# A change to a kernel

A Trainium2 kernel in raw Bass. Each change is traced through the code before it is run; then its result is given, and at the end why.

## The inputs

From the reference program:

~~~python
kernel_name = 'mk_lm_tower_d1_tok_ids1024_r4_20980b'
~~~

The reference program's inputs, by name, type and shape:

~~~text
x: int32 [8, 2048]
L0_tok_weight: float32 [256, 50257]
L0_tok_bias: float32 [256]
L0_attn_A_log: float32 [64]
L0_attn_WB: float32 [64, 256]
L0_attn_bB: float32 [64]
L0_attn_WC: float32 [64, 256]
L0_attn_bC: float32 [64]
L0_attn_Wd: float32 [1, 256]
L0_attn_bd: float32 [1]
L0_attn_Wo: float32 [256, 64]
L0_attn_bo: float32 [256]
L0_ffn_ln1_g: float32 [256]
L0_ffn_ln1_b: float32 [256]
L0_ffn_w1: float32 [1024, 256]
L0_ffn_b1: float32 [1024]
L0_ffn_ln2_g: float32 [1024]
L0_ffn_ln2_b: float32 [1024]
L0_ffn_w2: float32 [256, 1024]
L0_ffn_b2: float32 [256]
~~~

## The kernel

This version passes the check below. Parts that the changes do not touch are left out, as marked.

~~~python
from contextlib import ExitStack
import concourse.bass as bass
from concourse import mybir
ALU = mybir.AluOpType
ACT = mybir.ActivationFunctionType
# ... lines 6 to 11 stand in the diff
KD = D // P
N = 64
HID = 1024
KH = HID // P
BATCH, SEQ = 8, 2048
TG = 512
TILES = TG // P
UT = 2 * TILES
# ... lines 20 to 22 left out
WO = D + 2
TINY = 7
# ... lines 25 to 28 left out
class Unit:
    def __init__(self, pair, k):
        self.n = pair * CHUNKS + k
        self.slot = k % CHUNKS
        self.pair = pair + k // CHUNKS
def zero(x):
    return isinstance(x, int) and x == 0
# ... lines 36 to 42 left out
def lm_tower(nc, tokens, table, tok_bias, a_log, b_bias, d_bias, proj_w, wo_t, bo, ln1_g, ln1_b, w1_t, b1, ln2_g,
             ln2_b, w2_t, b2, out):
    with ExitStack() as ctx:
        def sb(name, shape, dt=F32):
            return ctx.enter_context(nc.sbuf_tensor(name, shape, dt))
        def ps(name):
            return ctx.enter_context(nc.psum_tensor(name, [P, TG], F32))
        def sem(name):
            return ctx.enter_context(nc.semaphore(name))
        ident = sb("ident", [P, P])
        ones = sb("ones", [P, P])
        ones_row = sb("ones_row", [P, TG])
        eps_col = sb("eps_col", [P, 1])
# ... lines 56 to 61 stand in the diff
        proj = sb("proj", [P, KD, 4 * N])
        wo2 = sb("wo2", [P, D])
        t1 = sb("t1", [P, KD, HID], F16)
        t2 = sb("t2", [P, KH, WO], F16)
# ... lines 66 to 74 left out
        bb_col = sb("bb_col", [P, 1])
# ... lines 76 to 86 left out
        g2_s = sb("g2_s", [P, KH])
        g2_inv = sb("g2_inv", [P, KH])
        idx = sb("idx", [P, CHUNKS, UT], I32)
# ... lines 90 to 100 stand in the diff
        ct = sb("ct", [P, TG])
        ct2 = sb("ct2", [P, TG])
        lc = sb("lc", [P, TG])
        r0 = sb("r0", [P, TG])
        er = sb("er", [P, TG])
        rn = sb("rn", [P, TG])
        zz = sb("zz", [P, TG])
        ssum = sb("ssum", [P, 2, TG])
        G = sb("G", [P, TG])
# ... lines 110 to 112 left out
        xn2 = sb("xn2", [P, UT, D])
        x_hi = sb("x_hi", [P, 2, KD, TG], F16)
        x_lo = sb("x_lo", [P, 2, KD, TG], F16)
        gf = sb("gf", [P, KH, TG])
        sq = sb("sq", [P, KH, TG])
        sq4 = sb("sq4", [P, KH // 2, TG])
# ... lines 119 to 125 stand in the diff
        s_var = sb("s_var", [P, TILES])
# ... lines 127 to 133 stand in the diff
        wide = sq[:, 0:2, :].rearrange("p a b -> p (a b)").rearrange("p (k n) -> p k n", k=KH)
        wide2 = sq[:, 2:4, :].rearrange("p a b -> p (a b)").rearrange("p (k n) -> p k n", k=KH)
        T = [ps("T0"), ps("T1")]
        H = [ps("H0"), ps("H1")]
        O = [ps("O0"), ps("O1")]
        X = [ps("X0"), ps("X1")]
# ... lines 140 to 149 left out
        bias_ps = sem("bias_ps")
        h_ready = sem("h_ready")
# ... lines 152 to 165 stand in the diff
        dsum_done = sem("dsum_done")
        dA_done = sem("dA_done")
# ... lines 168 to 174 left out
        z_done = sem("z_done")
        ssum_done = sem("ssum_done")
        g_done = sem("g_done")
        y_ps = sem("y_ps")
        h2_done = sem("h2_done")
# ... lines 180 to 184 left out
        end_added = sem("end_added")
        x2_ps = sem("x2_ps")
        x_hi_done = sem("x_hi_done")
        x_lo_done = sem("x_lo_done")
        hid_ps = sem("hid_ps")
        gelu_done = sem("gelu_done")
        sq_done = sem("sq_done")
# ... lines 192 to 194 left out
        o_ps = sem("o_ps")
        po_done = sem("po_done")
        sq_ps = sem("sq_ps")
        tiny = sem("tiny")
        s_rs_done = sem("s_rs_done")
        fin_q = sem("fin_q")
        out_done = sem("out_done")
# ... lines 202 to 208 left out
        def _(sp):
            def load_idx(v):
                if not zero(v.pair):
                    sp.wait_ge(gathered[v.slot], v.pair * (16 * UT))
                sp.dma_start(idx[:, v.slot, :], tokens[bass.ds(v.pair * CHUNKS + v.slot, 1), :, :].rearrange(
                    "a p t -> (a p) t")).then_inc(idx_in[v.slot], 16)
            def store(v, g):
                sp.wait_ge(out_done, v.n * UT + (g + 1) * TILES)
                dst = out[bass.ds(v.pair * 2 + g, 1), v.slot * TG:(v.slot + 1) * TG, :].rearrange(
                    "a (t p) d -> p (a t) d", p=P)
                sp.dma_start(dst, E[:, v.slot, g * TILES:(g + 1) * TILES, :]).then_inc(stored[v.slot], 16)
# ... lines 220 to 239 left out
        def _(pool):
# ... lines 241 to 246 left out
            def gather(v):
                pool.wait_ge(idx_in[v.slot], (v.pair + 1) * 16)
                if not zero(v.pair):
                    pool.wait_ge(stored[v.slot], v.pair * 32)
                pool.sem_inc(held_p, 1)
                for t in range(UT):
                    nc.gpsimd.indirect_dma_start(
                        out=E[:, v.slot, t, :], out_offset=None, in_=table,
                        in_offset=bass.IndirectOffsetOnAxis(ap=idx[:, v.slot, t:t + 1], axis=0),
                    ).then_inc(gathered[v.slot], 16)
            def add_row(v, row):
                return nc.gpsimd.tensor_tensor(E[:, v.slot, :, :], E[:, v.slot, :, :],
                                               row[:, :].unsqueeze(1).broadcast_to([P, UT, D]), ALU.add)
            def embed(v):
# ... lines 261 to 274 stand in the diff
                nc.gpsimd.tensor_scalar(rs2[:, :], mv2[:, :, 1], 1.0 + LN_EPS, LN_EPS * LN_EPS, ALU.mult,
                                        ALU.add).then_inc(rs2_sum, 1)
                pool.wait_ge(rs2_sum, v.n + 1)
                nc.gpsimd.tensor_tensor(rs2[:, :], rs2[:, :], half[:, :], ALU.pow).then_inc(rs2_done, 1)
            def add_end(v):
# ... lines 280 to 286 stand in the diff
                pool.wait_ge(sq_sum, n * 3 + 2)
                if not zero(n):
                    pool.wait_ge(sq_ps, n)
                nc.gpsimd.tensor_tensor(sq1[:, :], sq4[:, 0, :], sq4[:, 1, :], ALU.add).then_inc(sq_sum, 1)
            def root_hidden(n):
                pool.wait_ge(tiny, n * TINY + 5)
                nc.gpsimd.tensor_tensor(s_rs[:, :], s_var[:, :], half[:, 0:TILES], ALU.pow).then_inc(s_rs_done, 1)
            for c in range(3):
                gather(Unit(0, c))
            pool.wait_ge(pool_const, 4)
# ... lines 297 to 343 stand in the diff
                nc.scalar.activation(xa[:, :], xa[:, :], ACT.Exp, scale=-1.0).then_inc(xa_done, 1)
                act.wait_ge(xa_done, v.n * 3 + 2)
                nc.scalar.activation(xa[:, :], xa[:, :], ACT.Ln, bias=1.0).then_inc(xa_done, 1)
            def decay_part(v):
                act.wait_ge(delta_done, v.n + 1)
                if not zero(v.n):
                    act.wait_ge(v_done, v.n)
                nc.scalar.activation(dA[:, :], delta[:, :], ACT.Exp, scale=a_neg[:, :]).then_inc(dA_done, 1)
                act.wait_ge(dsum_done, v.n + 1)
                if not zero(v.n):
                    act.wait_ge(er_done, v.n)
                nc.scalar.activation(ct[:, :], dsum[:, v.slot % 2, 0:TG], ACT.Exp, scale=a_neg[:, :]).then_inc(ct_done, 1)
                act.wait_ge(ct_done, v.n + 1)
                nc.scalar.activation(lc[:, :], ct[:, :], ACT.Ln, bias=eps_col[:, :]).then_inc(lc_done, 1)
                act.wait_ge(lc_done, v.n + 1)
                if not zero(v.n):
                    act.wait_ge(rn_done, v.n)
                nc.scalar.activation(r0[:, :], lc[:, :], ACT.Exp, scale=-1.0).then_inc(r0_done, 1)
                if not zero(v.n):
                    act.wait_ge(g_done, v.n)
                nc.scalar.activation(ct2[:, :], ct[:, :], ACT.Square).then_inc(ct2_done, 1)
            def high_x(v, g):
                n = v.n * 2 + g
                act.wait_ge(x2_ps, n + 1)
                if not zero(v.n):
                    act.wait_ge(hid_ps, (n - 1) * KH)
# ... lines 370 to 398 stand in the diff
            act.wait_ge(prep_a, 1)
# ... lines 400 to 425 stand in the diff
        @block.vector
        def _(dve):
            steps = [0]
            def link(ins):
                steps[0] += 1
                ins.then_inc(prep_v, 1)
                dve.wait_ge(prep_v, steps[0])
# ... lines 433 to 464 left out
            link(nc.vector.tensor_scalar(a_neg[:, :], a_neg[:, :], -1.0, None, ALU.mult))
            link(nc.vector.tensor_scalar(a_inv[:, :], a_neg[:, :], EPS, -1.0, ALU.add, ALU.mult))
            link(nc.vector.reciprocal(a_inv[:, :], a_inv[:, :]))
            dve.wait_ge(bias_ps, 1)
            link(nc.vector.scalar_tensor_tensor(b1_eff[:, :], T[0][:, 0:KH], wscale[:, 0:1], b1_col[:, :], ALU.mult,
                                                ALU.add))
# ... lines 471 to 476 stand in the diff
                for t in range(UT):
                    last = nc.vector.bn_stats(st[:, t, :], E[:, v.slot, t, :])
                last.then_inc(st_done, 1)
                dve.wait_ge(st_done, v.n + 1)
                dve.sem_inc(held_v, 1)
                for t in range(UT):
                    last = nc.vector.bn_aggr(mv[:, t, :], st[:, t, :])
                last.then_inc(mv_done, 1)
            def normalise(v, dst, mv, rs, done):
                for t in range(UT):
                    last = nc.vector.tensor_scalar(dst[:, t, :], E[:, v.slot, t, :], mv[:, t, 0:1], rs[:, t:t + 1],
                                                   ALU.subtract, ALU.mult)
                    if t % TILES == TILES - 1:
# ... lines 490 to 508 stand in the diff
                    dve.wait_ge(dA_done, v.n)
                nc.vector.scalar_tensor_tensor(delta[:, :], xb[:, :], 0.0, xa[:, :], ALU.max, ALU.add).then_inc(delta_done, 1)
                if not zero(v.n):
                    dve.wait_ge(ct_done, v.n)
                if v.slot == 0:
                    nc.vector.memset(dsum[:, b, 0:1], 0.0).then_inc(carry_done, 1)
                else:
                    dve.wait_ge(dsum_done, v.n)
                    nc.vector.tensor_copy(dsum[:, b, 0:1], dsum[:, 1 - b, TG:TG + 1]).then_inc(carry_done, 1)
                dve.wait_ge(delta_done, v.n + 1)
# ... lines 519 to 536 stand in the diff
                                             ssum[:, 1 - b, TG - 1:TG] if v.slot else 0.0,
                                             ALU.mult, ALU.add).then_inc(ssum_done, 1)
                dve.wait_ge(ssum_done, v.n + 1)
                dve.wait_ge(ct2_done, v.n + 1)
                if not zero(v.n):
# ... lines 542 to 553 stand in the diff
            def normalise2(v):
                dve.wait_ge(rs2_done, v.n + 1)
                if not zero(v.n):
                    dve.wait_ge(x2_ps, v.n * 2)
                normalise(v, xn2, mv2, rs2, xn2_done)
            def low_x(v, g):
                n = v.n * 2 + g
                if not zero(v.n):
                    dve.wait_ge(hid_ps, (n - 1) * KH)
                for k in range(KD):
                    dve.wait_ge(x_hi_done, n * 2 + (k + 1))
                    nc.vector.scalar_tensor_tensor(x_lo[:, g, k, :], T[k][:, :], g1_s[:, k:k + 1], x_hi[:, g, k, :],
                                                   ALU.mult, ALU.subtract).then_inc(x_lo_done, 1)
# ... lines 567 to 575 stand in the diff
                step(n, 4, nc.vector.scalar_tensor_tensor(s_var[:, :], SQ_PS, 1.0 / HID, s_msq[:, :], ALU.mult,
                                                          ALU.subtract))
                step(n, 5, nc.vector.tensor_scalar(s_var[:, :], s_var[:, :], 0.0, LN_EPS, ALU.max, ALU.add))
            def hidden_scales(n):
                dve.wait_ge(s_rs_done, n + 1)
# ... lines 581 to 648 stand in the diff
            pe.wait_ge(prep_v, ABSUM_STEPS)
            nc.tensor.matmul(X[0][:, 0:2], ones[:, :], absum[:, :], start=True, stop=True).then_inc(abs_ps, 1)
            pe.wait_ge(prep_v, WIDE_STEPS)
            for m in range(KH):
                for k in range(KD):
                    nc.tensor.matmul(T[0][:, m:m + 1], w1_f[:, k, m * P:(m + 1) * P], b1n_col[:, k:k + 1],
                                     start=(k == 0), stop=(k == KD - 1))
            for w, x in ((wide, X[0]), (wide2, X[1])):
                for k in range(KH):
# ... lines 658 to 712 stand in the diff
                for t in range(TILES):
# ... lines 714 to 720 stand in the diff
                for m in range(KH):
                    if not (zero(n) and m < 2):
                        pe.wait_ge(gelu_done, n * KH + (m - 1))
                    for k in range(KD):
                        for x in (x_hi, x_lo):
# ... lines 726 to 731 stand in the diff
                    pe.wait_ge(tiny, n * TINY - 3)
                for t in range(TILES):
                    if not (zero(n) and t < 2):
                        pe.wait_ge(po_done, n * TILES + (t - 1))
                    for k in range(KH):
                        if t == 0:
                            pe.wait_ge(u_done, n * KH + (k + 1))
                        for x in (u_hi, u_lo):
# ... lines 740 to 778 stand in the diff
    import numpy as np
    import concourse.bacc as bacc
# ... lines 781 to 813 left out
~~~

## The check

Each version is built for the chip and then run in the instruction-level simulator with its race detector on. The run must end, and the outputs must be finite and agree with the reference within bounds. A version can fail by a data race, a semaphore race, a deadlock, NaN or inf, wrong values, a read of memory that it has not written, or a refusal by the build. The simulator fills memory that was never written with NaN and refuses most reads of bytes that still belong to an earlier tile.

## Change 1, to the kernel above

~~~diff
--- before.py
+++ after.py
@@ -6,6 +6,7 @@
 AX = mybir.AxisListType
 F32 = mybir.dt.float32
 F16 = mybir.dt.float16
+BF16 = mybir.dt.bfloat16
 I32 = mybir.dt.int32
 P = 128
 D = 256
@@ -56,6 +57,10 @@
         half = sb("half", [P, UT])
         tok_bias_b = sb("tok_bias_b", [P, D])
         bo_b = sb("bo_b", [P, D])
+        ones_bf = sb("ones_bf", [P, P], BF16)
+        bo_parts = sb("bo_parts", [P, 2, D], BF16)
+        bo_hi = sb("bo_hi", [P, D], BF16)
+        bo_rest = sb("bo_rest", [P, D])
         b2_b = sb("b2_b", [P, D])
         end_bias_b = sb("end_bias_b", [P, D])
         colsum_b = sb("colsum_b", [P, D])
@@ -90,11 +95,14 @@
         E = sb("E", [P, CHUNKS, UT, D])
         st1 = sb("st1", [P, UT, 6])
         mv1 = sb("mv1", [P, UT, 2])
+        nm1 = sb("nm1", [P, UT])
+        nb1 = sb("nb1", [P, UT])
         rs1 = sb("rs1", [P, UT])
         xn = sb("xn", [P, UT, D])
         xnT = sb("xnT", [P, KD, 2, TG])
         xb = sb("xb", [P, TG])
         xa = sb("xa", [P, TG])
+        bt = sb("bt", [P, 2, TG])
         delta = sb("delta", [P, TG])
         dsum = sb("dsum", [P, 2, TG + 1])
         dA = sb("dA", [P, TG])
@@ -119,7 +127,7 @@
         sq1 = sb("sq1", [P, TG])
         u_hi = sb("u_hi", [P, 2, KH, TG], F16)
         u_lo = sb("u_lo", [P, 2, KH, TG], F16)
-        po = sb("po", [P, TILES, WO])
+        po = sb("po", [P, 2, TILES, WO])
         s_sum = sb("s_sum", [P, TILES])
         s_mean = sb("s_mean", [P, TILES])
         s_msq = sb("s_msq", [P, TILES])
@@ -127,7 +135,6 @@
         s_rs = sb("s_rs", [P, TILES])
         s_alpha = sb("s_alpha", [P, TILES])
         s_beta = sb("s_beta", [P, TILES])
-        fin = sb("fin", [P, 2, D])
         w1_f, w2_f = [u_lo[:, g, :, :].rearrange("p a b -> p (a b)").bitcast(F32).rearrange("p (k n) -> p k n", k=k)
                       for g, k in ((0, KD), (1, KH))]
         scratch = gf[:, 0:4, :].rearrange("p a b -> p (a b)")
@@ -152,14 +159,15 @@
         st1_done = sem("st1_done")
         mv1_done = sem("mv1_done")
         rs1_sum = sem("rs1_sum")
+        nm1_done = sem("nm1_done")
         rs1_done = sem("rs1_done")
+        nb1_done = sem("nb1_done")
         xn_done = sem("xn_done")
-        bo_added = sem("bo_added")
         xt_ps = sem("xt_ps")
-        xt_a = sem("xt_a")
-        xt_v = sem("xt_v")
+        xt_done = sem("xt_done")
         proj_ps = sem("proj_ps")
         xb_done = sem("xb_done")
+        bt_done = sem("bt_done")
         xa_done = sem("xa_done")
         delta_done = sem("delta_done")
         carry_done = sem("carry_done")
@@ -261,14 +269,16 @@
                 pool.wait_ge(gathered[v.slot], (v.pair + 1) * (16 * UT))
                 add_row(v, tok_bias_b).then_inc(h_ready, 1)
             def norm1(v):
+                if not zero(v.n):
+                    pool.wait_ge(xn_done, v.n * 2)
                 pool.wait_ge(mv1_done, v.n + 1)
                 pool.sem_inc(held_p, 1)
                 nc.gpsimd.tensor_scalar(rs1[:, :], mv1[:, :, 1], 1.0, LN_EPS, ALU.mult, ALU.add).then_inc(rs1_sum, 1)
                 pool.wait_ge(rs1_sum, v.n + 1)
                 nc.gpsimd.tensor_tensor(rs1[:, :], rs1[:, :], half[:, :], ALU.pow).then_inc(rs1_done, 1)
-            def add_bo(v):
-                pool.wait_ge(xn_done, v.n * 2 + 2)
-                add_row(v, bo_b).then_inc(bo_added, 1)
+                pool.wait_ge(nm1_done, v.n + 1)
+                pool.wait_ge(rs1_done, v.n + 1)
+                nc.gpsimd.tensor_tensor(nb1[:, :], nm1[:, :], rs1[:, :], ALU.mult).then_inc(nb1_done, 1)
             def norm2(v):
                 pool.wait_ge(mv2_done, v.n + 1)
                 pool.sem_inc(held_p, 1)
@@ -280,7 +290,7 @@
                 pool.wait_ge(xn2_done, v.n * 2 + 2)
                 add_row(v, end_bias_b).then_inc(end_added, 1)
             def sum_squares(n):
-                pool.wait_ge(sq_done, n * KH + KH)
+                pool.wait_ge(sq_done, n * 4 + 4)
                 nc.gpsimd.tensor_tensor(sq4[:, :, :], sq[:, 0:4, :], sq[:, 4:8, :], ALU.add).then_inc(sq_sum, 1)
                 pool.wait_ge(sq_sum, n * 3 + 1)
                 nc.gpsimd.tensor_tensor(sq4[:, 0:2, :], sq4[:, 0:2, :], sq4[:, 2:4, :], ALU.add).then_inc(sq_sum, 1)
@@ -297,47 +307,60 @@
             pool.wait_ge(small_in, SMALL)
             embed(Unit(0, 0))
             norm1(Unit(0, 0))
-            add_bo(Unit(0, 0))
             embed(Unit(0, 1))
+            norm1(Unit(0, 1))
+            embed(Unit(0, 2))
+            norm1(Unit(0, 2))
             norm2(Unit(0, 0))
             add_end(Unit(0, 0))
-            norm1(Unit(0, 1))
-            add_bo(Unit(0, 1))
             def stage(pair, k, left):
                 n = Unit(pair, k).n
                 if not zero(n):
                     root_hidden(n * 2 - 1)
-                if left >= 2:
-                    embed(Unit(pair, k + 2))
                 sum_squares(n * 2)
                 if left >= 3:
                     gather(Unit(pair, k + 3))
-                if left >= 2:
-                    norm1(Unit(pair, k + 2))
                 root_hidden(n * 2)
                 if left >= 1:
                     norm2(Unit(pair, k + 1))
+                if left >= 3:
+                    embed(Unit(pair, k + 3))
                 sum_squares(n * 2 + 1)
+                if left >= 3:
+                    norm1(Unit(pair, k + 3))
                 if left >= 1:
                     add_end(Unit(pair, k + 1))
-                if left >= 2:
-                    add_bo(Unit(pair, k + 2))
             schedule(pool, stage)
             root_hidden(UNITS * 2 - 1)
         @block.scalar
         def _(act):
-            def copy_xt(v):
-                for h in range(2):
-                    act.wait_ge(xt_ps, v.n * 2 + (h + 1))
-                    if not zero(v.n):
-                        act.wait_ge(proj_ps, v.n)
-                    nc.scalar.copy(xnT[:, 0, h, :], T[0][:, :]).then_inc(xt_a, 1)
-            def softplus_part(v):
+            def normalise1(v, h):
+                act.wait_ge(nb1_done, v.n + 1)
+                if not zero(v.n):
+                    act.wait_ge(xt_ps, v.n * 2)
+                for t in range(h * TILES, (h + 1) * TILES):
+                    last = nc.scalar.activation(xn[:, t, :], E[:, v.slot, t, :], ACT.Identity, scale=rs1[:, t:t + 1],
+                                                bias=nb1[:, t:t + 1])
+                    if t % TILES == TILES - 1:
+                        last.then_inc(xn_done, 1)
+            def copy_xt(v, h):
+                act.wait_ge(xt_ps, v.n * 2 + (h + 1))
+                if not zero(v.n):
+                    act.wait_ge(proj_ps, v.n)
+                nc.scalar.copy(xnT[:, 0, h, :], T[0][:, :])
+                nc.scalar.copy(xnT[:, 1, h, :], T[1][:, :]).then_inc(xt_done, 1)
+            def projected(v):
+                b = v.slot % 2
                 act.wait_ge(proj_ps, v.n + 1)
                 if not zero(v.n):
                     act.wait_ge(delta_done, v.n)
                 nc.scalar.activation(xb[0:N, :], X[0][N:P, :], ACT.Identity, bias=bd_col[N:P, :]).then_inc(xb_done, 1)
                 nc.scalar.activation(xb[N:P, :], X[1][0:N, :], ACT.Identity, bias=bd_col[0:N, :]).then_inc(xb_done, 1)
+                if not (isinstance(v.n, int) and v.n < 2):
+                    act.wait_ge(z_done, v.n - 1)
+                nc.scalar.activation(bt[0:N, b, :], X[0][0:N, :], ACT.Identity, bias=bb_col[0:N, :]).then_inc(bt_done, 1)
+                nc.scalar.activation(bt[N:P, b, :], X[1][N:P, :], ACT.Identity, bias=bb_col[N:P, :]).then_inc(bt_done, 1)
+            def softplus_part(v):
                 act.wait_ge(xb_done, v.n * 2 + 2)
                 nc.scalar.activation(xa[:, :], xb[:, :], ACT.Abs).then_inc(xa_done, 1)
                 act.wait_ge(xa_done, v.n * 3 + 1)
@@ -370,29 +393,32 @@
                 for k in range(KD):
                     nc.scalar.activation(x_hi[:, g, k, :], T[k][:, :], ACT.Identity,
                                          scale=g1_s[:, k:k + 1]).then_inc(x_hi_done, 1)
-            def gelu(v, g):
+            def gelu(v, g, between={}):
                 n = v.n * 2 + g
                 def square(m):
-                    act.wait_ge(gelu_done, n * KH + (m + 1))
-                    nc.scalar.activation(sq[:, m, :], gf[:, m, :], ACT.Square).then_inc(sq_done, 1)
+                    act.wait_ge(gelu_done, n * KH + (m + 2))
+                    nc.scalar.activation(sq[:, m:m + 2, :], gf[:, m:m + 2, :], ACT.Square).then_inc(sq_done, 1)
                 for m in range(KH):
                     act.wait_ge(hid_ps, n * KH + (m + 1))
                     if not zero(n):
                         act.wait_ge(u_done, n * KH + (m + 1 - KH))
-                        act.wait_ge(sq_done, n * KH + (m + 1 - KH))
+                        if m % 2 == 0:
+                            act.wait_ge(sq_done, n * 4 + (m // 2 - 3))
                     nc.scalar.activation(gf[:, m, :], H[m % 2][:, :], ACT.Gelu, scale=gelu_scale[:, :],
                                          bias=b1_eff[:, m:m + 1]).then_inc(gelu_done, 1)
-                    if m == 0 and not zero(n):
+                    if m == 1 and not zero(n):
                         act.wait_ge(sq_sum, n * 3 - 2)
-                    if m:
-                        square(m - 1)
-                square(KH - 1)
+                    if m % 2 == 0 and m:
+                        square(m - 2)
+                    if m in between:
+                        between[m]()
+                square(KH - 2)
             def copy_out(v, g, t):
                 n = v.n * 2 + g
                 act.wait_ge(o_ps, n * TILES + (t + 1))
-                if not zero(n):
-                    act.wait_ge(out_done, n * TILES + (t + 1 - TILES))
-                nc.scalar.copy(po[:, t, :], O[t % 2][:, 0:WO]).then_inc(po_done, 1)
+                if not zero(v.n):
+                    act.wait_ge(out_done, (n - 2) * TILES + (t + 1))
+                nc.scalar.copy(po[:, g, t, :], O[t % 2][:, 0:WO]).then_inc(po_done, 1)
             nc.scalar.preload_act_table_set("natural_log_exp_and_others")
             act.wait_ge(small_in, SMALL)
             nc.scalar.activation(a_soft[:, :], a_col[:, :], ACT.Abs).then_inc(prep_a, 1)
@@ -400,26 +426,42 @@
             nc.scalar.activation(a_soft[:, :], a_soft[:, :], ACT.Exp, scale=-1.0).then_inc(prep_a, 1)
             act.wait_ge(prep_a, 2)
             nc.scalar.activation(a_soft[:, :], a_soft[:, :], ACT.Ln, bias=1.0).then_inc(prep_a, 1)
-            copy_xt(Unit(0, 0))
-            softplus_part(Unit(0, 0))
-            decay_part(Unit(0, 0))
+            first, second = Unit(0, 0), Unit(0, 1)
+            normalise1(first, 0)
+            normalise1(first, 1)
+            copy_xt(first, 0)
+            copy_xt(first, 1)
+            projected(first)
+            softplus_part(first)
+            decay_part(first)
+            normalise1(second, 0)
+            normalise1(second, 1)
+            copy_xt(second, 0)
+            copy_xt(second, 1)
+            projected(second)
+            softplus_part(second)
+            high_x(first, 0)
             def stage(pair, k, left):
-                u, after = Unit(pair, k), Unit(pair, k + 1)
-                high_x(u, 0)
-                if left >= 1:
-                    copy_xt(after)
-                gelu(u, 0)
+                u, after, then = Unit(pair, k), Unit(pair, k + 1), Unit(pair, k + 2)
+                gelu(u, 0, {
+                    1: lambda: normalise1(then, 0),
+                    2: lambda: normalise1(then, 1),
+                    3: lambda: copy_xt(then, 0),
+                    5: lambda: copy_xt(then, 1)} if left >= 2 else {})
+                high_x(u, 1)
+                if left >= 2:
+                    projected(then)
                 if left >= 1:
                     nc.scalar.preload_act_table_set("natural_log_exp_and_others")
-                    softplus_part(after)
+                    decay_part(after)
                 copy_out(u, 0, 0)
-                copy_out(u, 0, 1)
+                if left >= 2:
+                    softplus_part(then)
+                for t in range(1, TILES):
+                    copy_out(u, 0, t)
+                gelu(u, 1)
                 if left >= 1:
-                    decay_part(after)
-                copy_out(u, 0, 2)
-                copy_out(u, 0, 3)
-                high_x(u, 1)
-                gelu(u, 1)
+                    high_x(after, 0)
                 for t in range(TILES):
                     copy_out(u, 1, t)
             schedule(act, stage)
@@ -471,6 +513,18 @@
             link(nc.vector.tensor_copy(colsum_b[:, :], X[0][:, 0:D]))
             link(nc.vector.scalar_tensor_tensor(end_bias_b[:, :], X[1][:, 0:D], wscale[:, 1:2], b2_b[:, :], ALU.mult,
                                                 ALU.add))
+            link(nc.vector.memset(ones_bf[:, :], 1.0))
+            link(nc.vector.memset(bo_parts[:, :, :], 0.0))
+            for q in (0, 32, 64):
+                row = bo_parts[q:q + 1, 0, :]
+                link(nc.vector.tensor_copy(row, bo_b[q:q + 1, :] if q == 0 else bo_rest[q:q + 1, :]))
+                link(nc.vector.tensor_copy(bo_parts[q:q + 1, 1, :], row))
+                if q == 0:
+                    link(nc.vector.tensor_copy(bo_hi[:, :], bo_b[:, :]))
+                    link(nc.vector.tensor_tensor(bo_rest[:, :], bo_b[:, :], bo_hi[:, :], ALU.subtract))
+                if q == 32:
+                    link(nc.vector.tensor_copy(bo_hi[:, :], bo_rest[:, :]))
+                    link(nc.vector.tensor_tensor(bo_rest[:, :], bo_rest[:, :], bo_hi[:, :], ALU.subtract))
             assert steps[0] == PREP_STEPS
             dve.wait_ge(pool_const, 4)
             def stats(v, st, mv, st_done, mv_done):
@@ -490,19 +544,12 @@
                         last.then_inc(done, 1)
             def stats1(v):
                 dve.wait_ge(h_ready, v.n + 1)
+                if not zero(v.n):
+                    dve.wait_ge(nb1_done, v.n)
                 stats(v, st1, mv1, st1_done, mv1_done)
-            def normalise1(v):
-                dve.wait_ge(rs1_done, v.n + 1)
-                if not zero(v.n):
-                    dve.wait_ge(xt_ps, v.n * 2)
-                normalise(v, xn, mv1, rs1, xn_done)
-            def copy_xt(v):
-                for h in range(2):
-                    dve.wait_ge(xt_ps, v.n * 2 + (h + 1))
-                    if not zero(v.n):
-                        dve.wait_ge(proj_ps, v.n)
-                    nc.vector.tensor_copy(xnT[:, 1, h, :], T[1][:, :]).then_inc(xt_v, 1)
-            def recurrence(v):
+                dve.wait_ge(mv1_done, v.n + 1)
+                nc.vector.tensor_scalar(nm1[:, :], mv1[:, :, 0], -1.0, None, ALU.mult).then_inc(nm1_done, 1)
+            def step_sums(v):
                 b = v.slot % 2
                 dve.wait_ge(xa_done, v.n * 3 + 3)
                 if not zero(v.n):
@@ -519,18 +566,19 @@
                 dve.wait_ge(carry_done, v.n + 1)
                 nc.vector.tensor_tensor_scan(dsum[:, b, 1:TG + 1], ones_row[:, :], delta[:, :], dsum[:, b, 0:1],
                                              ALU.mult, ALU.add).then_inc(dsum_done, 1)
+            def recurrence(v):
+                b = v.slot % 2
                 dve.wait_ge(r0_done, v.n + 1)
                 nc.vector.scalar_tensor_tensor(er[:, :], ct[:, :], EPS, r0[:, :], ALU.add, ALU.mult).then_inc(er_done, 1)
                 dve.wait_ge(er_done, v.n + 1)
                 nc.vector.scalar_tensor_tensor(rn[:, :], er[:, :], -2.0, r0[:, :], ALU.add, ALU.mult).then_inc(rn_done, 1)
                 dve.wait_ge(rn_done, v.n + 1)
+                dve.wait_ge(dA_done, v.n + 1)
                 nc.vector.scalar_tensor_tensor(zz[:, :], dA[:, :], -1.0, rn[:, :], ALU.add, ALU.mult).then_inc(v_done, 1)
                 dve.wait_ge(v_done, v.n + 1)
-                nc.vector.scalar_tensor_tensor(zz[0:N, :], X[0][0:N, :], bb_col[0:N, :], zz[0:N, :], ALU.add,
-                                               ALU.mult).then_inc(z_done, 1)
-                nc.vector.scalar_tensor_tensor(zz[N:P, :], X[1][N:P, :], bb_col[N:P, :], zz[N:P, :], ALU.add,
-                                               ALU.mult).then_inc(z_done, 1)
-                dve.wait_ge(z_done, v.n * 2 + 2)
+                dve.wait_ge(bt_done, v.n * 2 + 2)
+                nc.vector.tensor_tensor(zz[:, :], bt[:, b, :], zz[:, :], ALU.mult).then_inc(z_done, 1)
+                dve.wait_ge(z_done, v.n + 1)
                 if v.slot:
                     dve.wait_ge(ssum_done, v.n)
                 nc.vector.tensor_tensor_scan(ssum[:, b, :], ones_row[:, :], zz[:, :],
@@ -542,12 +590,10 @@
                     dve.wait_ge(y_ps, v.n * 4)
                 nc.vector.scalar_tensor_tensor(G[:, :], ssum[:, b, :], a_inv[:, :], ct2[:, :], ALU.mult,
                                                ALU.mult).then_inc(g_done, 1)
-            def residual(v):
-                dve.wait_ge(bo_added, v.n + 1)
-                for q in range(4):
-                    dve.wait_ge(y_ps, v.n * 4 + (q + 1))
-                    e = E[:, v.slot, 2 * q:2 * q + 2, :].rearrange("p t d -> p (t d)")
-                    nc.vector.tensor_tensor(e, X[q % 2][:, :], e, ALU.add).then_inc(h2_done, 1)
+            def residual(v, q):
+                dve.wait_ge(y_ps, v.n * 4 + (q + 1))
+                e = E[:, v.slot, 2 * q:2 * q + 2, :].rearrange("p t d -> p (t d)")
+                nc.vector.tensor_tensor(e, X[q % 2][:, :], e, ALU.add).then_inc(h2_done, 1)
             def stats2(v):
                 dve.wait_ge(h2_done, v.n * 4 + 4)
                 stats(v, st2, mv2, st2_done, mv2_done)
@@ -567,9 +613,9 @@
             def step(n, i, ins):
                 ins.then_inc(tiny, 1)
                 dve.wait_ge(tiny, n * TINY + i)
-            def hidden_variance(n):
+            def hidden_variance(n, g):
                 dve.wait_ge(po_done, n * TILES + TILES)
-                step(n, 1, nc.vector.tensor_tensor(s_sum[:, :], po[:, :, D], po[:, :, D + 1], ALU.add))
+                step(n, 1, nc.vector.tensor_tensor(s_sum[:, :], po[:, g, :, D], po[:, g, :, D + 1], ALU.add))
                 step(n, 2, nc.vector.tensor_scalar(s_mean[:, :], s_sum[:, :], 1.0 / (US * HID), None, ALU.mult))
                 step(n, 3, nc.vector.tensor_tensor(s_msq[:, :], s_mean[:, :], s_mean[:, :], ALU.mult))
                 dve.wait_ge(sq_ps, n + 1)
@@ -581,68 +627,83 @@
                 step(n, 6, nc.vector.tensor_scalar(s_alpha[:, :], s_rs[:, :], alpha_scale[:, :], None, ALU.mult))
                 step(n, 7, nc.vector.scalar_tensor_tensor(s_beta[:, :], s_mean[:, :], -US, s_alpha[:, :], ALU.mult,
                                                           ALU.mult))
-            def finish(v, g, t):
+            def finish_first(v, g, t):
                 n = v.n * 2 + g
-                e = E[:, v.slot, g * TILES + t, :]
-                dve.wait_ge(end_added, v.n + 1)
-                nc.vector.scalar_tensor_tensor(fin[:, t % 2, :], colsum_b[:, :], s_beta[:, t:t + 1], e, ALU.mult,
-                                               ALU.add).then_inc(fin_q, 1)
+                if t == 0:
+                    dve.wait_ge(tiny, n * TINY + 7)
+                    dve.wait_ge(end_added, v.n + 1)
+                nc.vector.scalar_tensor_tensor(E[:, v.slot, g * TILES + t, :], colsum_b[:, :], s_beta[:, t:t + 1],
+                                               E[:, v.slot, g * TILES + t, :], ALU.mult, ALU.add).then_inc(fin_q, 1)
+            def finish_last(v, g, t):
+                n = v.n * 2 + g
                 dve.wait_ge(fin_q, n * TILES + (t + 1))
-                nc.vector.scalar_tensor_tensor(e, po[:, t, 0:D], s_alpha[:, t:t + 1], fin[:, t % 2, :], ALU.mult,
-                                               ALU.add).then_inc(out_done, 1)
-            def split_hidden(v, g, before):
+                nc.vector.scalar_tensor_tensor(E[:, v.slot, g * TILES + t, :], po[:, g, t, 0:D], s_alpha[:, t:t + 1],
+                                               E[:, v.slot, g * TILES + t, :], ALU.mult, ALU.add).then_inc(out_done, 1)
+            def finish(v, g):
+                for t in range(TILES):
+                    finish_first(v, g, t)
+                for t in range(TILES):
+                    finish_last(v, g, t)
+            def split_hidden(v, g, between={}):
                 n = v.n * 2 + g
-                for m in range(KH):
+                if not zero(v.n):
+                    dve.wait_ge(o_ps, (n - 1) * TILES)
+                def high(m):
                     dve.wait_ge(gelu_done, n * KH + (m + 1))
-                    if m == 0 and not zero(v.n):
-                        dve.wait_ge(o_ps, (n - 1) * TILES)
                     nc.vector.tensor_scalar(u_hi[:, g, m, :], gf[:, m, :], g2_s[:, m:m + 1], None,
                                             ALU.mult).then_inc(u_hi_done, 1)
+                high(0)
+                for m in range(KH):
+                    if m + 1 < KH:
+                        high(m + 1)
                     dve.wait_ge(u_hi_done, n * KH + (m + 1))
                     nc.vector.scalar_tensor_tensor(u_lo[:, g, m, :], gf[:, m, :], g2_s[:, m:m + 1], u_hi[:, g, m, :],
                                                    ALU.mult, ALU.subtract).then_inc(u_done, 1)
-                    if before is not None:
-                        if m == 1:
-                            hidden_variance(n - 1)
-                        if m == 3:
-                            hidden_scales(n - 1)
-                        if m >= TILES:
-                            finish(before, 1 - g, m - TILES)
+                    for f in between.get(m, ()):
+                        f()
             first = Unit(0, 0)
             stats1(first)
-            normalise1(first)
-            copy_xt(first)
+            step_sums(first)
             recurrence(first)
-            residual(first)
+            stats1(Unit(0, 1))
+            for q in range(4):
+                residual(first, q)
             stats2(first)
+            step_sums(Unit(0, 1))
+            stats1(Unit(0, 2))
             normalise2(first)
-            stats1(Unit(0, 1))
-            normalise1(Unit(0, 1))
+            low_x(first, 0)
             def stage(pair, k, left):
                 u, after, then = Unit(pair, k), Unit(pair, k + 1), Unit(pair, k + 2)
-                low_x(u, 0)
-                if left >= 1:
-                    copy_xt(after)
-                split_hidden(u, 0, None if zero(u.n) else Unit(pair, k - 1))
+                before, n = Unit(pair, k - 1), u.n * 2
+                split_hidden(u, 0, {} if zero(u.n) else {
+                    1: [lambda: hidden_variance(n - 1, 1)],
+                    3: [lambda: hidden_scales(n - 1)],
+                    4: [lambda: finish(before, 1)]})
+                low_x(u, 1)
                 if left >= 1:
                     recurrence(after)
                 if left >= 2:
-                    stats1(then)
-                low_x(u, 1)
-                split_hidden(u, 1, u)
+                    step_sums(then)
                 if left >= 1:
-                    residual(after)
-                    stats2(after)
-                if left >= 2:
-                    normalise1(then)
+                    residual(after, 0)
+                    residual(after, 1)
+                split_hidden(u, 1, {
+                    2: [lambda: hidden_variance(n, 0)],
+                    3: [lambda: residual(after, 2), lambda: residual(after, 3)] if left >= 1 else [],
+                    4: [lambda: stats2(after)] if left >= 1 else [],
+                    5: [lambda: hidden_scales(n)],
+                    6: [lambda: normalise2(after)] if left >= 1 else []})
                 if left >= 1:
-                    normalise2(after)
+                    low_x(after, 0)
+                finish(u, 0)
+                if left >= 3:
+                    stats1(Unit(pair, k + 3))
             schedule(dve, stage)
             last, n = Unit(PAIRS - 1, CHUNKS - 1), UNITS * 2 - 1
-            hidden_variance(n)
+            hidden_variance(n, 1)
             hidden_scales(n)
-            for t in range(TILES):
-                finish(last, 1, t)
+            finish(last, 1)
         @block.tensor
         def _(pe):
             pe.wait_ge(pool_const, 4)
@@ -658,55 +719,40 @@
                     last = nc.tensor.matmul(x[:, 0:D], w[:, k, :], w2_f[:, k, :], start=(k == 0), stop=(k == KH - 1))
             last.then_inc(bias_ps, 1)
             pe.wait_ge(prep_v, PREP_STEPS)
+            def turn(x, g, done):
+                for k in range(KD):
+                    for t in range(TILES):
+                        last = nc.tensor.transpose(T[k][:, t * P:(t + 1) * P], x[:, g * TILES + t, k * P:(k + 1) * P],
+                                                   ident[:, :])
+                last.then_inc(done, 1)
             def turn_embeddings(v, h):
                 pe.wait_ge(xn_done, v.n * 2 + (h + 1))
-                if h == 0:
-                    if not zero(v.n):
-                        pe.wait_ge(x_hi_done, v.n * 4 - 2)
-                        pe.wait_ge(x_lo_done, v.n * 4 - 2)
-                else:
-                    pe.wait_ge(xt_a, v.n * 2 + 1)
-                    pe.wait_ge(xt_v, v.n * 2 + 1)
-                for k in range(KD):
-                    for t in range(TILES):
-                        last = nc.tensor.transpose(T[k][:, t * P:(t + 1) * P], xn[:, h * TILES + t, k * P:(k + 1) * P],
-                                                   ident[:, :])
-                last.then_inc(xt_ps, 1)
+                turn(xn, h, xt_ps)
             def project(v):
-                pe.wait_ge(xt_a, v.n * 2 + 2)
-                pe.wait_ge(xt_v, v.n * 2 + 2)
-                if not zero(v.n):
-                    pe.wait_ge(h2_done, v.n * 4)
+                pe.wait_ge(xt_done, v.n * 2 + 2)
+                if not zero(v.n):
+                    pe.wait_ge(h2_done, 4 if isinstance(v.n, int) and v.n == 1 else v.n * 4 - 4)
+                    pe.wait_ge(xb_done, v.n * 2)
+                    pe.wait_ge(bt_done, v.n * 2)
                 for h in range(2):
                     for k in range(KD):
                         last = nc.tensor.matmul(X[h][:, :], proj[:, k, h * P:(h + 1) * P], xnT[:, k, h, :],
                                                 start=(k == 0), stop=(k == KD - 1))
                 last.then_inc(proj_ps, 1)
-            def attention_out(v):
+            def attention_out(v, q):
+                h = q // 2
                 pe.wait_ge(g_done, v.n + 1)
-                for q in range(4):
-                    h = q // 2
-                    if q >= 2:
-                        pe.wait_ge(h2_done, v.n * 4 + (q - 1))
-                    for i in range(2):
-                        t = (q % 2) * 2 + i
-                        last = nc.tensor.matmul(X[q % 2][:, i * D:(i + 1) * D], G[h * N:(h + 1) * N, t * P:(t + 1) * P],
-                                                wo2[h * N:(h + 1) * N, :], start=True, stop=True)
-                    last.then_inc(y_ps, 1)
+                if q >= 2 or not zero(v.n):
+                    pe.wait_ge(h2_done, v.n * 4 + (q - 1 if q >= 2 else 0))
+                nc.tensor.matmul(X[q % 2][:, :], ones_bf[:, :], bo_parts[:, :, :], start=True, stop=False)
+                for i in range(2):
+                    t = (q % 2) * 2 + i
+                    last = nc.tensor.matmul(X[q % 2][:, i * D:(i + 1) * D], G[h * N:(h + 1) * N, t * P:(t + 1) * P],
+                                            wo2[h * N:(h + 1) * N, :], start=False, stop=(i == 1))
+                last.then_inc(y_ps, 1)
             def turn_stream(v, g):
                 pe.wait_ge(xn2_done, v.n * 2 + (g + 1))
-                if g == 0:
-                    if not zero(v.n):
-                        pe.wait_ge(x_hi_done, v.n * 4)
-                        pe.wait_ge(x_lo_done, v.n * 4)
-                    else:
-                        pe.wait_ge(xt_a, 2)
-                        pe.wait_ge(xt_v, 2)
-                for k in range(KD):
-                    for t in range(TILES):
-                        last = nc.tensor.transpose(T[k][:, t * P:(t + 1) * P], xn2[:, g * TILES + t, k * P:(k + 1) * P],
-                                                   ident[:, :])
-                last.then_inc(x2_ps, 1)
+                turn(xn2, g, x2_ps)
             def square_sums(n):
                 pe.wait_ge(sq_sum, n * 3 + 3)
                 pe.wait_ge(po_done, n * TILES + 3)
@@ -714,7 +760,7 @@
                     last = nc.tensor.matmul(SQ_PS[:, t:t + 1], sq1[:, t * P:(t + 1) * P], ones[:, 0:1], start=True,
                                             stop=True)
                 last.then_inc(sq_ps, 1)
-            def first_product(v, g):
+            def first_product(v, g, between={}):
                 n = v.n * 2 + g
                 pe.wait_ge(x_hi_done, n * 2 + 2)
                 pe.wait_ge(x_lo_done, n * 2 + 2)
@@ -726,6 +772,8 @@
                             last = nc.tensor.matmul(H[m % 2][:, :], t1[:, k, m * P:(m + 1) * P], x[:, g, k, :],
                                                     start=(k == 0 and x is x_hi), stop=(k == KD - 1 and x is x_lo))
                     last.then_inc(hid_ps, 1)
+                    for f in between.get(m, ()):
+                        f()
             def second_product(v, g):
                 n = v.n * 2 + g
                 if not zero(n):
@@ -740,39 +788,64 @@
                             last = nc.tensor.matmul(O[t % 2][:, 0:WO], x[:, g, k, t * P:(t + 1) * P], t2[:, k, :],
                                                     start=(k == 0 and x is u_hi), stop=(k == KH - 1 and x is u_lo))
                     last.then_inc(o_ps, 1)
-            first = Unit(0, 0)
-            for h in range(2):
-                turn_embeddings(first, h)
+            def banks_read(xt=None, x=None):
+                if xt is not None:
+                    pe.wait_ge(xt_done, xt)
+                else:
+                    pe.wait_ge(x_hi_done, x * 2)
+                    pe.wait_ge(x_lo_done, x * 2)
+            first, second = Unit(0, 0), Unit(0, 1)
+            turn_embeddings(first, 0)
+            banks_read(xt=1)
+            turn_embeddings(first, 1)
             project(first)
-            attention_out(first)
+            pe.wait_ge(xb_done, 2)
+            pe.wait_ge(bt_done, 2)
+            for q in range(4):
+                attention_out(first, q)
+            turn_embeddings(second, 0)
+            banks_read(xt=3)
+            turn_embeddings(second, 1)
+            project(second)
+            turn_stream(first, 0)
             def stage(pair, k, left):
-                u, after = Unit(pair, k), Unit(pair, k + 1)
-                turn_stream(u, 0)
+                u, after, then = Unit(pair, k), Unit(pair, k + 1), Unit(pair, k + 2)
+                n = u.n * 2
+                def embeddings(h):
+                    if h == 0:
+                        banks_read(x=n + 1)
+                    else:
+                        banks_read(xt=then.n * 2 + 1)
+                    turn_embeddings(then, h)
+                first_product(u, 0, {
+                    1: [] if zero(u.n) else [lambda: square_sums(n - 1)],
+                    3: [lambda: embeddings(0)] if left >= 2 else [],
+                    5: [lambda: embeddings(1)] if left >= 2 else []})
+                if left >= 2:
+                    project(then)
+                    banks_read(xt=then.n * 2 + 2)
+                else:
+                    banks_read(x=n + 1)
+                turn_stream(u, 1)
+                second_product(u, 0)
+                if left >= 2:
+                    pe.wait_ge(xb_done, then.n * 2 + 2)
+                    pe.wait_ge(bt_done, then.n * 2 + 2)
                 if left >= 1:
-                    for h in range(2):
-                        turn_embeddings(after, h)
-                    project(after)
-                if not zero(u.n):
-                    square_sums(u.n * 2 - 1)
-                first_product(u, 0)
-                second_product(u, 0)
+                    attention_out(after, 0)
+                    attention_out(after, 1)
+                first_product(u, 1, {
+                    1: [lambda: square_sums(n)],
+                    3: [lambda: attention_out(after, 2), lambda: attention_out(after, 3)] if left >= 1 else []})
                 if left >= 1:
-                    pe.wait_ge(xt_a, after.n * 2 + 2)
-                    pe.wait_ge(xt_v, after.n * 2 + 2)
-                else:
-                    pe.wait_ge(x_hi_done, u.n * 4 + 2)
-                    pe.wait_ge(x_lo_done, u.n * 4 + 2)
-                turn_stream(u, 1)
-                square_sums(u.n * 2)
-                first_product(u, 1)
-                if left >= 1:
-                    attention_out(after)
+                    banks_read(x=n + 2)
+                    turn_stream(after, 0)
                 second_product(u, 1)
             schedule(pe, stage)
             square_sums(UNITS * 2 - 1)
 ABSUM_STEPS = 3
 WIDE_STEPS = 3 + 4 + 6 + 1 + 5 + KH + 4
-PREP_STEPS = WIDE_STEPS + 1 + 4 + 3
+PREP_STEPS = WIDE_STEPS + 1 + 4 + 3 + 12
 def kernel(x, L0_tok_weight, L0_tok_bias, L0_attn_A_log, L0_attn_WB, L0_attn_bB, L0_attn_WC, L0_attn_bC, L0_attn_Wd,
            L0_attn_bd, L0_attn_Wo, L0_attn_bo, L0_ffn_ln1_g, L0_ffn_ln1_b, L0_ffn_w1, L0_ffn_b1, L0_ffn_ln2_g,
            L0_ffn_ln2_b, L0_ffn_w2, L0_ffn_b2):
~~~

### Trace

1. The diff, hunk by hunk.
   - Aliases and SBUF: BF16; `ones_bf`, `bo_parts`, `bo_hi`, `bo_rest`, `nm1`, `nb1`, `bt`; `po` doubled, `fin` gone.
   - Semaphores: `nm1_done`, `nb1_done`, `xt_done`, `bt_done` replace `bo_added`, `xt_a`, `xt_v`.
   - Pool: `norm1` builds `nb1`, `add_bo` is gone, embed and norm1 run three units ahead.
   - ScalarE: `normalise1`, both `copy_xt` halves, `projected` fills `xb` and `bt`, squares go in pairs, `copy_out` uses `po[:, g]`.
   - VectorE: bias split in prep; `step_sums` leaves `recurrence`; residual per q; finish through E in place; `split_hidden` takes callbacks.
   - PE: the bias enters through a bf16 matmul, T and X waits move, callbacks go inside `first_product`. `PREP_STEPS` gains 12.

2. Bias split. Links are 2, then q=0 gives 4, q=32 gives 4, q=64 gives 2: 12 in all, as the constant says. Row 0 holds bf16(bo), row 32 bf16 of the first remainder, row 64 the second remainder; other rows are 0. A product with all ones adds the three parts on every output partition, near fp32. PE waits `PREP_STEPS` before any use. `bo_b` is read by VectorE; its load wait lies in left-out lines, and the prep already reads `b2_b`, a neighbour.

3. PSUM group. `start=True` covers all 512 columns of X[q%2]; then G with K=64 adds to columns 0:256 and 256:512 with `start=False`. The Trainium skill's PSUM page says a matmul without first_mm adds where the bit is set, and all 512 columns are set. No other group opens in that bank between. The rhs is [P,2,256] against an output [P,512], equal in elements and contiguous.

4. Are `nb1`, `nm1`, `rs1` safe for one buffer? Pool `norm1(v)` waits `xn_done >= 2v`, so ScalarE has finished v-1. `stats1(v)` waits `nb1_done >= v` before mv1 and nm1 change. `nb1` waits `nm1_done >= v+1` and `rs1_done >= v+1`. ScalarE waits `nb1_done >= v+1`, and xn waits `xt_ps >= 2v`. E is rewritten by `residual` only after `y_ps`, which descends from `xn_done`. Closed.

5. Prologue order. Pool `norm1(1)` needs xn_done 2: ScalarE gives it. Pool `norm1(2)` needs xn_done 4 and mv1_done 3. The latter needs VectorE past `step_sums(1)`, which needs softplus of unit 1, which needs PE `project(second)` with `h2_done >= 4`. The four residuals of unit 0 stand before that on VectorE and need only `attention_out(first)`. ScalarE `normalise1(second)` needs nb1_done 2, issued by Pool before it blocks. No cycle.

6. T banks. Stage u starts with T holding `turn_stream(u,0)`. `embeddings(0)` after m=3 waits x counts (2u+1)*2. `embeddings(1)` waits xt_done 2(u+2)+1, then project waits +2, and `turn_stream(u,1)` follows. `turn_stream(u+1,0)` waits x counts (2u+2)*2. Stage 0: 2, 5, 6, 4. Each equals all reads of the prior contents.

7. Can PE and ScalarE block each other inside `gelu(u,0)`? ScalarE order: gelu 0, 1, normalise1(then,0), gelu 2, normalise1(then,1), gelu 3, copy_xt 0, gelu 4, 5, copy_xt 1. PE after product 3 transposes half 0, with its xn ready after gelu 1. Products 4 and 5 need gelu_done 3 and 4, given before copy 0. Half 1 needs copy 0. No back edge. Could `square_sums(2u-1)` after product 1 stall? It needs Pool `sum_squares(2u-1)` and po_done (2u-1)*4+3, both from stage u-1.

8. X banks. `project(u+2)` waits h2_done 4u+4, all residuals of unit u; unit 1 is special with 4; unit 2 gives 4. Attention for u+1 follows after xb_done and bt_done 2(u+2)+2, so ScalarE has left X. Its q=0,1 wait 4(u+1); q=2 waits +1 and q=3 waits +2. Residuals 0 and 1 precede `split_hidden(u,1)`, and residuals 2 and 3 follow high(4), whose gelu needs PE only past attention 2 and 3. Closed. The final unit has no such callbacks.

9. Recurrence buffers. `bt[b]` is reused two units on, guarded by z_done >= v-1, and z_done now counts one per unit. `delta` waits dA_done >= v, `dsum` waits ct_done >= v, `dA` waits v_done >= v; the added dA_done wait covers the read. In stage u ScalarE runs projected(u+2), decay(u+1), copy_out(u,0,0), softplus(u+2). VectorE runs recurrence(u+1), step_sums(u+2). Decay needs delta_done u+2, from stage u-1. No cycle.

10. Squares. `square(m)` waits gelu n*8+m+2, four per n. gf reuse: m=0 waits 4n-3, the first pair of n-1; for n=1 that is 1. sq reuse waits sq_sum 3n-2 before the first square at m=2. Pool waits 4n+4. Counts agree.

11. Output side. `copy_out(u,g,t)` waits out_done (n-2)*4+t+1, the earlier user of po[:, g, t]. At u=1, g=0, t=0 that is 1. `finish_first` waits end_added u+1 and tiny, and `finish_last` waits fin_q. s_alpha of n=2u survives until `finish(u,0)`, since the next scales come in the following stage. Variance 2u is at m=2, its root is on Pool, and scales are at m=5. `second_product` waits tiny 7n-3, step 4 of n-1, always issued earlier on VectorE.

12. Pool in stage u: `gather(u+3)` precedes `root_hidden(2u)`. It needs unit u-1 stored, which needs `finish(u-1,1)` at m=4 of the first split, before variance 2u. Then norm2(u+1) has stats2 at m=4, normalise2 is at m=6, and embed(u+3) precedes VectorE's `stats1(u+3)` at stage end. The sync queue's order is left out; the order of stores is unchanged.

13. Space. Added: 256+1024+512+1024+32+32+4096+4128 = 11104 bytes; removed 2048; net 9056. Printed large buffers come to about 208744 bytes. The small columns and left-out lines add perhaps 2 KB against about 212800 usable. The full total cannot be formed, so this stays the open risk.

14. Operands. Pool touches only SBUF. ScalarE reads PSUM partitions 64:128 into 64:128, and the shifted form already existed. The bf16 rows start at 0, 32 and 64. All are legal by the lines shown.

15. Forecast: no fault followed from the lines. The riskiest new access is the write of X by `project(then)` ahead of attention for the unit between, closed by `v.n * 4 - 4` and the later bt_done wait. The remaining doubt is SBUF space and the unseen lines. A pass is expected.

Verdict before the run: it passes the check (chance of passing: 80 in 100).

### Result

The version passed the check.

## Why change 1 passed

A near version failed with a data race:

~~~text
RaceCondition: Single-core race (core 0)
WRITE(fin) without proper synchronization with prior op READ(fin) which is DVE instruction #227, but this WRITE is only synchronized with DVE instructions through #225.
Prior Instruction I-3124 : DVE TensorScalarPtr wait:S[fin_q]>=1 out=[dt.float32@E_set:[[8192, 128], [1, 256]]] in=[dt.float32@po_set:[[2064, 128], [1, 256]], dt.float32@s_alpha_set:[[4, 128], [1, 1]], dt.float32@fin_set:[[512, 128], [1, 256]]] op0=AluOpType.mult reverse0=False op1=AluOpType.add reverse1=False apply_transpose=False is_tensor_scalar_addr=False is_scalar_tensor_tensor=True is_tensor_tensor_scan=False negate_second_output=False  update:S[out_done]++1
[cut]
~~~

From that version to this one:

~~~diff
--- before.py
+++ after.py
@@ -136,5 +136,4 @@
         s_alpha = sb("s_alpha", [P, TILES])
         s_beta = sb("s_beta", [P, TILES])
-        fin = sb("fin", [P, 2, D])
         w1_f, w2_f = [u_lo[:, g, :, :].rearrange("p a b -> p (a b)").bitcast(F32).rearrange("p (k n) -> p k n", k=k)
                       for g, k in ((0, KD), (1, KH))]
@@ -634,5 +633,5 @@
                     dve.wait_ge(tiny, n * TINY + 7)
                     dve.wait_ge(end_added, v.n + 1)
-                nc.vector.scalar_tensor_tensor(fin[:, t % 2, :], colsum_b[:, :], s_beta[:, t:t + 1],
+                nc.vector.scalar_tensor_tensor(E[:, v.slot, g * TILES + t, :], colsum_b[:, :], s_beta[:, t:t + 1],
                                                E[:, v.slot, g * TILES + t, :], ALU.mult, ALU.add).then_inc(fin_q, 1)
             def finish_last(v, g, t):
@@ -640,10 +639,9 @@
                 dve.wait_ge(fin_q, n * TILES + (t + 1))
                 nc.vector.scalar_tensor_tensor(E[:, v.slot, g * TILES + t, :], po[:, g, t, 0:D], s_alpha[:, t:t + 1],
-                                               fin[:, t % 2, :], ALU.mult, ALU.add).then_inc(out_done, 1)
+                                               E[:, v.slot, g * TILES + t, :], ALU.mult, ALU.add).then_inc(out_done, 1)
             def finish(v, g):
-                finish_first(v, g, 0)
                 for t in range(TILES):
-                    if t + 1 < TILES:
-                        finish_first(v, g, t + 1)
+                    finish_first(v, g, t)
+                for t in range(TILES):
                     finish_last(v, g, t)
             def split_hidden(v, g, between={}):
~~~

The near version broke at the output scratch in `finish`. Here `finish_first` writes its sum into `E[:, v.slot, g * TILES + t, :]`, a separate 256-column slice for each t. `finish_last` reads and overwrites that slice after `dve.wait_ge(fin_q, n * TILES + (t + 1))`. Four firsts followed by four lasts therefore share no scratch.

The near version kept two `fin` slices and issued first(0), first(1), last(0), first(2). The last(0) wait, `fin_q>=1`, proves only first(0) complete. first(2) then rewrites `fin[:, 0, :]` while last(0) may still be reading it. The message fits: prior read #227 waits on `fin_q>=1`, and synchronisation reaches #225. Likely #225 to #227 are first(0), first(1) and last(0) of n=0, and the write is first(2).

The old kernel also alternated `fin`, but issued last(t) straight after first(t). The `fin_q` wait for t+1, met by an instruction behind last(t), covered last(t) before first(t+2).

The deciding rule is the message's: a DVE write must be synchronised with the earlier DVE read of the same bytes. The VectorE page measures same-engine read-after-write without a semaphore as unsafe; it does not measure this write-after-read.

On a chip. No chip run of this version is shown, and a pass in the simulator leaves that open.

The trace in hindsight. The forecast was right. Step 11 comes closest, with "`finish_last` waits fin_q", but it never says that each t has its own slice of E, or why all four firsts may precede the lasts. Step 15 names `project(then)` as the riskiest access; no run singles it out.

Recounted: 12 added links; T-bank waits 2, 5, 6, 4 at stage 0; `h2_done` 4u+4; 9056 bytes net; 208744 bytes of printed large buffers.

The pass settles for the build and simulator the space doubt of step 13, the `bo_b` load wait in left-out lines of step 2, and the unseen sync queue of step 12.

To carry over. When a two-step update on VectorE is reordered so that the next first step is issued ahead of the previous last step, check which instruction each semaphore wait proves complete before a scratch slice is rewritten; with one slice per trip the reuse disappears.
